# A change to a kernel

A Trainium2 kernel in raw Bass. Each change is traced through the code before it is run; then its result is given, and at the end why.

## The inputs

From the reference program:

~~~python
kernel_name = 'mk_macaron_d1_jaxref_r4_5a853a'
_drawn_inputs = setup_inputs
def setup_inputs(seed: int=0):
    np.random.seed(seed)
    _w = jnp.asarray
    def _L0_attn_setup():
        import jax, jax.numpy as jnp
        import numpy as np
        B, S, D, H = (2, 512, 256, 16)
        HD = D // H
        key = jax.random.key(seed)
        ks = jax.random.split(key, 5)
        return {'x': jax.random.normal(ks[0], (B, S, D), dtype=jnp.float32), 'qkv_w': jax.random.normal(ks[1], (3 * D, D), dtype=jnp.float32) * (1.0 / np.sqrt(D)), 'qkv_b': jax.random.normal(ks[2], (3 * D,), dtype=jnp.float32) * 0.02, 'proj_w': jax.random.normal(ks[3], (D, D), dtype=jnp.float32) * (1.0 / np.sqrt(D)), 'proj_b': jax.random.normal(ks[4], (D,), dtype=jnp.float32) * 0.02}
    _L0_attn_in = _L0_attn_setup()
    def _L0_ffn_setup():
        import jax, jax.numpy as jnp
        import numpy as np
        TOP_K = 4
        CAP_FACTOR = 4
        def swiglu(x, w1, w2, w3):
            return jax.nn.silu(x @ w1) * (x @ w3) @ w2
        key = jax.random.key(seed)
        ks = jax.random.split(key, 8)
        B, S, D, H, E = (2, 512, 256, 128, 32)
        Hs = 2 * H
        sd = lambda *sh: 1.0 / np.sqrt(sh[-2])
        x = jax.random.normal(ks[0], (B, S, D), dtype=jnp.float32)
        Wg = jax.random.normal(ks[1], (D, E), dtype=jnp.float32) * (1.0 / np.sqrt(D))
        W1 = jax.random.normal(ks[2], (E, D, H), dtype=jnp.float32) * (1.0 / np.sqrt(D))
        W3 = jax.random.normal(ks[3], (E, D, H), dtype=jnp.float32) * (1.0 / np.sqrt(D))
        W2 = jax.random.normal(ks[4], (E, H, D), dtype=jnp.float32) * (1.0 / np.sqrt(H))
        Ws1 = jax.random.normal(ks[5], (D, Hs), dtype=jnp.float32) * (1.0 / np.sqrt(D))
        Ws3 = jax.random.normal(ks[6], (D, Hs), dtype=jnp.float32) * (1.0 / np.sqrt(D))
        Ws2 = jax.random.normal(ks[7], (Hs, D), dtype=jnp.float32) * (1.0 / np.sqrt(Hs))
        return {'x': x, 'Wg': Wg, 'W1': W1, 'W2': W2, 'W3': W3, 'Ws1': Ws1, 'Ws2': Ws2, 'Ws3': Ws3}
    _L0_ffn_in = _L0_ffn_setup()
    _d = {'L0_attn_x': _L0_attn_in['x'], 'L0_attn_qkv_w': _L0_attn_in['qkv_w'], 'L0_attn_qkv_b': _L0_attn_in['qkv_b'], 'L0_attn_proj_w': _L0_attn_in['proj_w'], 'L0_attn_proj_b': _L0_attn_in['proj_b'], 'L0_ffn_Wg': _L0_ffn_in['Wg'], 'L0_ffn_W1': _L0_ffn_in['W1'], 'L0_ffn_W2': _L0_ffn_in['W2'], 'L0_ffn_W3': _L0_ffn_in['W3'], 'L0_ffn_Ws1': _L0_ffn_in['Ws1'], 'L0_ffn_Ws2': _L0_ffn_in['Ws2'], 'L0_ffn_Ws3': _L0_ffn_in['Ws3']}
    _x0 = _d['L0_attn_x']
    _d['L0_attn_x'] = jax.random.normal(jax.random.fold_in(jax.random.key(seed), 1), (1, 4096, 256), dtype=_x0.dtype)
    del _x0
    return _d
def setup_inputs(seed=0):
    import zlib
    import numpy as np
    out = dict(_drawn_inputs(seed))
    spreads = {}
    factors = {'L0_attn_proj_b': 3.162}
    for name, (base, spread) in spreads.items():
        noise = np.random.default_rng([zlib.crc32(name.encode()), seed]).standard_normal(out[name].shape)
        drawn = base * np.exp(spread * noise) if base else spread * noise
        out[name] = jnp.asarray(drawn.astype(out[name].dtype))
    for name, factor in factors.items():
        out[name] = (out[name] * factor).astype(out[name].dtype)
    return out
~~~

## The kernel

This version passes the check below. Parts that the changes do not touch are left out, as marked.

~~~python
import numpy as np
import concourse.bass as bass
from concourse import mybir
from contextlib import ExitStack
F32 = mybir.dt.float32
BF16 = mybir.dt.bfloat16
F16 = mybir.dt.float16
I32 = mybir.dt.int32
ACT = mybir.ActivationFunctionType
ALU = mybir.AluOpType
AX = mybir.AxisListType.X
P = 128
T = 4096
D = 256
DC = D // P
NT = T // P
E = 32
# ... lines 18 to 20 left out
TOPK = 4
CAP = 4 * T * TOPK // E
NJ = T * TOPK // P + E
# ... lines 24 to 26 left out
EPS = 1e-5
BLK = 512
NB = T // BLK
TPB = BLK // P
# ... lines 31 to 35 left out
SHIFT_ROW = 2 * HD
# ... lines 37 to 39 left out
HALF_ROWS = P // 2
# ... lines 41 to 49 left out
    def sem(name):
        if name not in made:
            made[name] = nc.alloc_semaphore(f"{stage}_{name}")
        return made[name]
    return sem
class Chain:
    def __init__(self, eng, sem):
        self.eng, self.sem, self.n, self.base = eng, sem, 0, 0
    def mark(self, ins):
        self.n += 1
        ins.then_inc(self.sem, 1)
    def join(self):
        self.eng.wait_ge(self.sem, self.base + self.n)
    def link(self, ins):
        self.mark(ins)
        self.join()
# ... lines 66 to 91 left out
def carried(eng, seen):
    eng.sem_inc(seen, 1)
def has(j, d, count):
    return 0 <= j + d < count if isinstance(j, int) else True
def build(nc, a, out):
    ctx = ExitStack()
    with ctx:
        sem = semaphores(nc, "k", None)
        def sb(name, shape, dt, c=ctx):
            return c.enter_context(nc.sbuf_tensor(name, shape, dt))
        def pb(name, shape, dt, c):
            return c.enter_context(nc.psum_tensor(name, shape, dt))
        def dram(name, shape, dt):
            return nc.dram_tensor(name, shape, dt, kind="Internal").ap()
        xn_d = dram("xn_d", (T, D), F32)
# ... lines 107 to 109 left out
        head_d = dram("head_d", (NB, D, BLK), F32)
        WE = sb("WE", [P, E, WCOLS], F32)
# ... lines 112 to 118 stand in the diff
        spare = spare[:, 2 * NT * D:]
        series_room = spare[:, 0:T // 2]
        norms = series_room[0:NH, :].bitcast(BF16)
        pwt = spare[:, T // 2:T // 2 + DC * D].rearrange("p (c d) -> p c d", c=DC)
        out_bias = spare[:, T // 2 + DC * D:T // 2 + (DC + 1) * D]
        spare = spare[:, T // 2 + (DC + 1) * D:]
        ident = sb("ident", [P, P], F32)
        with nc.Block() as block:
            @block.sync
            def _(sp):
                for b in range(NB):
                    sp.dma_start(X[:, b * TPB:(b + 1) * TPB, :],
                                 a["x"][0][b * BLK:(b + 1) * BLK, :].rearrange("(t p) d -> p t d", p=P))\
                      .then_inc(sem(f"x_in{b}"), 16)
            @block.gpsimd
            def _(pool):
                pool.memset(ident[:, :], 0.0).then_inc(sem("ident0"), 1)
                pool.wait_ge(sem("ident0"), 1)
                pool.affine_select(out=ident[:, :], in_=ident[:, :], compare_op=ALU.not_equal, fill=1.0,
                                   base=0, pattern=[[-1, P]], channel_multiplier=1).then_inc(sem("ident0"), 1)
        with ExitStack() as c:
            heads_sem = semaphores(nc, "a", c)
            query_norm = sb("query_norm", [NH, NB], F32, c)
            key_norm = sb("key_norm", [NH, NB], F32, c)
            key_mean = sb("key_mean", [NH, 1], F32, c)
            safe = sb("safe", [1, 1], I32, c)
# ... lines 145 to 171 stand in the diff
    xn_d, pair_d = env["xn_d"], env["pair_d"]
    with ExitStack() as keep:
        sem = semaphores(nc, f"f{L}", keep)
# ... lines 175 to 182 left out
        with ExitStack() as late:
# ... lines 184 to 186 left out
            route(nc, a, L, sem, sb, pb, X, XNT, WE, env, ident, xn_d, slot_token, tile_expert, pair_slot,
                  slot_key, slot_weight, slot8, room)
            experts(nc, a, L, sem, sb, pb, WE, ident, xn_d, pair_d, slot_token, tile_expert,
                    slot_key, slot_weight, slot8, pair_weight, ws1, ws3, ws2, env)
        if L == 0:
            combine_project(nc, a, sem, sb, pb, X, XNT, pair_d, pair_slot, pair_weight, ws1, ws3, ws2, ident, env)
        else:
            combine(nc, a, L, sem, sb, pb, X, XNT, pair_d, pair_slot, pair_weight, ws1, ws3, ws2, env)
# ... lines 195 to 206 stand in the diff
        A1 = sb(f"A1{L}", [P, NT, E], F32, c)
        M = sb(f"M{L}", [P, NT, E], BF16, c)
        R = sb(f"R{L}", [P, NT + 1, E], BF16, c)
        top8 = sb(f"top8{L}", [P, NT, 8], F32, c)
        row1 = sb(f"row1{L}", [P, NT], F32, c)
        row2 = sb(f"row2{L}", [P, NT], F32, c)
        base = sb(f"base{L}", [P, E], F32, c)
        earlier = sb(f"earlier{L}", [P, P], BF16, c)
# ... lines 215 to 225 left out
        iota_i = sb(f"iota_i{L}", [P, NJ], I32, c)
        iota_h = sb(f"iota_h{L}", [P, NJ], F16, c)
        iota_f = sb(f"iota_f{L}", [P, NJ], F32, c)
        number_i = sb(f"number_i{L}", [P, NT], I32, c)
        number = sb(f"number{L}", [P, NT], F32, c)
# ... lines 231 to 238 left out
        one = sb(f"one{L}", [P, 1], F32, c)
        at_row = room[:, U * D:U * D + TOPK * P].bitcast(F16).rearrange("p (k q) -> p k q", k=2 * TOPK)
        at_tile = sb(f"at_tile{L}", [P, 2 * TOPK, NJ], F16, c)
        tok_f = sb(f"tok_f{L}", [P, NJ], F32, c)
        psT = [pb(f"psT{i}_{L}", [P, DC * P], F32, c) for i in range(2)]
        psL = pb(f"psL{L}", [P, NT * E], F32, c)
# ... lines 245 to 265 stand in the diff
                                      a[w][:, c * P:(c + 1) * P, :].rearrange("e p h -> p e h"))\
# ... lines 267 to 273 stand in the diff
                pool.memset(slot_token[:, NJ:], 0)
                pool.memset(A2[:, NT:, :], 0.0)
# ... lines 276 to 281 left out
                pool.memset(earlier[:, :], 1.0).then_inc(sem("consts"), 1)
                pool.memset(upto[:, :], 1.0).then_inc(sem("consts"), 1)
                pool.memset(R[:, 0, :], 0.0).then_inc(sem("consts"), 1)
                pool.wait_ge(sem("consts"), 3)
                pool.affine_select(out=earlier[:, :], in_=earlier[:, :], compare_op=ALU.is_gt, fill=0.0,
                                   base=0, pattern=[[1, P]], channel_multiplier=-1).then_inc(sem("consts"), 1)
                pool.affine_select(out=upto[:, 0:E], in_=upto[:, 0:E], compare_op=ALU.is_ge, fill=0.0,
                                   base=0, pattern=[[1, E]], channel_multiplier=-1).then_inc(sem("consts"), 1)
                pool.affine_select(out=upto[:, E:2 * E], in_=upto[:, E:2 * E], compare_op=ALU.is_gt, fill=0.0,
# ... lines 291 to 296 stand in the diff
                    pool.wait_ge(sem("row_onehot"), i * 2 + 1)
                    pool.tensor_copy(lo_now[:, :, :], lo_f[:, bass.ds(i * 2, 2), 0:1]).then_inc(sem("row_fetched"), 1)
                    pool.wait_ge(sem("row_fetched"), i + 1)
                    for w in range(2):
                        pool.wait_ge(sem("placed"), i * (2 * TOPK) + (w * TOPK + 1))
                        carried(pool, sem("seen_row"))
                        pool.tensor_scalar(at_row[:, w * TOPK, :], iota_h[:, 0:P], lo_now[:, w, :], None,
# ... lines 304 to 319 stand in the diff
                    for w in range(2):
                        for k in range(TOPK // 2):
                            act.wait_ge(sem("act_onehot"), i * TOPK + (w * (TOPK // 2) + k + 1))
                            act.activation(apart[:, w * (TOPK // 2) + k, :], iota_h[:, 0:P], ACT.Abs, bias=neg_lo[:, bass.ds(i * 2 + w, 1), k + TOPK // 2])\
# ... lines 324 to 330 left out
                               .then_inc(sem("act_onehot"), 1)
# ... lines 332 to 357 stand in the diff
                    w = slice(b * 512, (b + 1) * 512)
                    pe.matmul(psR[:, w], earlier[:, :], Mf[:, w], start=True, stop=False)
                    pe.matmul(psR[:, w], ones[:, :], Rf[:, w], start=False, stop=True)
                pe.matmul(psM[0:E, 0:1], R[:, NT, :], ones[:, 0:1], start=True, stop=True).then_inc(sem("ranked"), 1)
                pe.wait_ge(sem("sized"), 1)
                pe.matmul(psM[:, 64:128], ones[0:E, :], spread[:, :], start=True, stop=True)
                pe.matmul(psM[0:E, 1:2], upto[:, 0:E], tiles_bf[:, :], start=True, stop=True).then_inc(sem("ends"), 1)
                pe.wait_ge(sem("past"), 1)
                pe.matmul(psM[0:1, 128:128 + NJ], ones[0:E, 0:1], past[:, :], start=True, stop=True).then_inc(sem("owners"), 1)
                pe.matmul(psI[:, 0:NJ], zeros[:, :], zrow[:, :], start=True, stop=False)
                pe.sem_inc(sem("placed"), 2 * TOPK)
                for t in range(NT):
                    for k in range(TOPK):
# ... lines 371 to 374 left out
                        elif k >= TOPK // 2:
                            pe.wait_ge(sem("act_onehot"), t * (TOPK // 2) + (k - TOPK // 2) + 1 + TOPK)
                        pe.matmul(psI[:, 0:NJ], at_row[:, b, :], at_tile[:, b, :],
                                  start=False, stop=False, skip_group_check=True).then_inc(sem("placed"), 1)
                pe.matmul(psI[:, 0:NJ], zeros[:, :], zrow[:, :], start=False, stop=True).then_inc(sem("all_placed"), 1)
            @block.vector
# ... lines 381 to 420 stand in the diff
                link(v.tensor_scalar(cnt_i[:, :], cnt_i[:, :], 7, None, ALU.arith_shift_right))
                link(v.tensor_copy(tiles_f[:, :], cnt_i[:, :]))
                mark(v.tensor_copy(tiles_bf[:, :], tiles_f[:, :]))
                join()
                v.tensor_scalar(spread[:, :], upto[:, :], tiles_f[:, :], None, ALU.mult).then_inc(sem("sized"), 1)
                v.wait_ge(sem("ends"), 1)
                link(v.tensor_copy(end_col[:, :], psM[0:E, 1:2]))
                link(v.tensor_scalar(base[:, :], psM[:, 64 + E:64 + 2 * E], float(P), None, ALU.mult))
                v.tensor_scalar(past[:, :], iota_f[0:E, :], end_col[:, :], None, ALU.is_ge).then_inc(sem("past"), 1)
# ... lines 430 to 449 left out
                v.sem_inc(sem("lo_ready"), 1)
# ... lines 451 to 464 left out
def experts(nc, a, L, sem, sb, pb, WE, ident, xn_d, pair_d, slot_token, tile_expert,
            slot_key, slot_weight, slot8, pair_weight, ws1, ws3, ws2, env):
    U = 4
    gathered = [env["sem"](f"gathered{u}") for u in range(U)]
    with ExitStack() as c:
# ... lines 470 to 482 left out
        with nc.Block() as block:
            @block.gpsimd
            def _(pool):
                pool.tensor_copy(index[:, 0, :], slot_token[:, 0:U]).then_inc(sem("indexed"), 1)
                with pool.Fori(0, NJ // (LAPS * U)) as i:
                    for w in range(LAPS):
                        g = i * LAPS + w
                        pool.tensor_copy(index[:, (w + 1) % LAPS, :], slot_token[:, bass.ds((g + 1) * U, U)])\
                            .then_inc(sem("indexed"), 1)
                        pool.wait_ge(sem("indexed"), g + 1)
                        for u in range(U):
                            pool.wait_ge(sem("x_turned"), g * U + (u + 1))
                            carried(pool, sem("index_seen"))
                            pool.indirect_dma_start(xg[:, u, :], None, xn_d,
                                                    bass.IndirectOffsetOnAxis(ap=index[:, w, u:u + 1], axis=0))\
                                .then_inc(gathered[u], 16)
# ... lines 499 to 587 left out
            def _(sp):
                sp.dma_start(ws1, a["Ws1"].rearrange("(c p) h -> p c h", p=P)).then_inc(sem("ws"), 16)
                sp.dma_start(ws3, a["Ws3"].rearrange("(c p) h -> p c h", p=P)).then_inc(sem("ws"), 16)
                sp.dma_start(ws2, a["Ws2"].rearrange("(c p) d -> p c d", p=P)).then_inc(sem("ws"), 16)
                with sp.Fori(0, NJ // U) as i:
                    for u in range(U):
                        j = i * U + u
                        sp.wait_ge(sem("ob_ready"), j + 1)
                        sp.dma_start(pair_d[bass.ds(j * P, P), :], ob[:, u, :]).then_inc(sem(f"stored{u}"), 16)
                for u in range(U):
                    sp.wait_ge(sem(f"stored{u}"), 16 * (1 + NJ // U))
def combine(nc, a, L, sem, sb, pb, X, XNT, pair_d, pair_slot, pair_weight, ws1, ws3, ws2, env):
# ... lines 600 to 602 left out
    y_in = [env["sem"](f"y_in{s}") for s in range(YS)]
    with ExitStack() as c:
# ... lines 605 to 610 left out
        with nc.Block() as block:
            @block.sync
            def _(sp):
                for t in range(NT):
                    sp.wait_ge(sem("y_used"), (t + 1) * TOPK + YS)
                    sp.wait_ge(sem("z_added"), t + 3)
                    sp.dma_start(out[0, t * P:(t + 1) * P, :], X[:, t, :]).then_inc(sem("out"), 16)
                sp.wait_ge(sem("out"), 16 * NT)
            @block.gpsimd
            def _(pool):
                pool.sem_inc(sem("y_used"), YS)
                for t in range(NT):
                    pool.wait_ge(sem("y_used"), (t + 1) * TOPK)
                    carried(pool, sem("seen_pool"))
                    for k in range(TOPK):
                        s = t % AHEAD * TOPK + k
                        pool.indirect_dma_start(Y[:, s, :], None, pair_d,
                                                bass.IndirectOffsetOnAxis(ap=pair_slot[:, t, k:k + 1], axis=0))\
                            .then_inc(y_in[s], 16)
            @block.tensor
            def _(pe):
                def up(b, piece):
                    m, side = piece // 2, piece % 2
                    if side == 0:
# ... lines 635 to 641 stand in the diff
                def down(b, u):
                    if u == 0:
# ... lines 644 to 650 left out
                pe.sem_inc(sem("z_added"), 2)
                pe.sem_inc(sem("s_hid"), HSC)
# ... lines 653 to 660 left out
            def _(act):
                for b in range(NB):
                    for m in range(HSC):
                        act.wait_ge(sem("s_up"), b * HSC + (m + 1))
                        act.wait_ge(sem("s_hid"), b * HSC + (m + 1))
                        act.activation(gate[:, m, :], psA[m][:, :], ACT.Silu).then_inc(sem("s_gate"), 1)
            @block.vector
            def _(v):
# ... lines 669 to 671 left out
                def gathered(t, k):
                    b, s = t // TPB, t % TPB * TOPK + k
                    v.wait_ge(y_in[s], b * 16 + (16 + L * 16 * NT // AHEAD))
                    v.scalar_tensor_tensor(X[:, t, :], Y[:, s, :], pair_weight[:, t, k:k + 1],
                                           X[:, t, :], ALU.mult, ALU.add).then_inc(sem("y_used"), 1)
# ... lines 677 to 694 left out
def attention(nc, a, env):
    sem, sb, pb = env["heads_sem"], env["sb"], env["pb"]
    X, V, ops, spare, ident = env["X"], env["V"], env["ops"], env["spare"], env["ident"]
    part_d, shift_d, head_d = env["part_d"], env["shift_d"], env["head_d"]
    Q, K = [ops[:, 2 * r, :] for r in range(2)], [ops[:, 2 * r + 1, :] for r in range(2)]
# ... lines 700 to 706 stand in the diff
    link(v.scalar_tensor_tensor(span[:, :], square_sum[:, :], float(D), span[:, :], ALU.mult, ALU.add))
    link(v.tensor_scalar(expo_i[:, :], span[:, :].bitcast(I32), 23, None, ALU.arith_shift_right))
    link(v.tensor_copy(expo_f[:, :], expo_i[:, :]))
    link(v.scalar_tensor_tensor(expo_f[:, 0:HB], expo_f[:, HB:], 2.0, expo_f[:, 0:HB], ALU.add, ALU.subtract))
# ... lines 711 to 714 left out
    link(v.tensor_scalar(power[:, 0:HB], expo_f[:, 0:HB], 2.0 ** 23, 127.0 * 2 ** 23, ALU.mult, ALU.add))
# ... lines 716 to 719 left out
def combine_project(nc, a, f_sem, sb, pb, X, XNT, pair_d, pair_slot, pair_weight, ws1, ws3, ws2, ident, env):
    AHEAD = 4
    YS = AHEAD * TOPK
    NE = 2 * D // P
# ... lines 724 to 726 left out
    LAG = TPB + 3
    SLOTS = NT + LAG + 1
    y_in = [env["sem"](f"y_in{s}") for s in range(YS)]
    sem = env["heads_sem"]
# ... lines 731 to 734 left out
    pwt, out_bias = env["pwt"], env["out_bias"]
# ... lines 736 to 743 left out
    with ExitStack() as c:
# ... lines 745 to 748 left out
        stats = sb("astats", [P, NT, 6], F32, c)
        mv = sb("amv", [P, NT, 2], F32, c)
        var = sb("avar", [P, NT], F32, c)
        dev = sb("adev", [P, NT], F32, c)
        rstd = sb("arstd", [P, NT], F32, c)
        xn = sb("axn", [P, TPB, D], F32, c)
# ... lines 755 to 773 left out
        psT = pb("psTa", [P, 2, DC, P], F32, c)
        psQ = [pb(f"psQ{i}", [P, BLK], F32, c) for i in range(QB)]
        psV = pb("psV", [P, D], F32, c)
        with nc.Block() as block:
            @block.sync
            def _(sp):
# ... lines 780 to 787 left out
                for r in range(2):
                    for n in range(2):
                        at = n * HALF_ROWS + SHIFT_ROW
# ... lines 791 to 807 left out
                for e in range(NE):
                    sp.wait_ge(sem(f"part_stored{e}"), 16 * NB)
                sp.wait_ge(sem("zeros_out"), 32)
            @block.gpsimd
            def _(pool):
# ... lines 813 to 823 left out
                pool.sem_inc(f_sem("y_used"), YS)
# ... lines 825 to 833 left out
            def _(pe):
                def up(b, piece):
                    m, side = piece // 2, piece % 2
                    if side == 0 and b * HSC + m >= 1:
                        pe.wait_ge(f_sem("s_gate"), b * HSC + m)
                    if side == 1 and b * HSC + m >= 1:
# ... lines 840 to 846 stand in the diff
                    b, u = t // TPB, t % TPB
                    if u == 0:
# ... lines 849 to 855 left out
                def turn(b, pair):
                    pe.wait_ge(sem("xn_ready"), b * TPB + 2 * pair + 2)
                    if 2 * b + pair >= 1:
                        pe.wait_ge(sem("xnt_ready"), 2 * b + pair)
                    for u in range(2):
                        for c in range(DC):
                            last = pe.transpose(psT[:, u, c, :], xn[:, 2 * pair + u, c * P:(c + 1) * P], ident[:, :])
                    last.then_inc(sem("turned"), 1)
                def value(b, u):
                    t = b * TPB + u
                    pe.wait_ge(sem("xnt_ready"), 2 * b + u // 2 + 1)
# ... lines 867 to 877 left out
                def query_key(b, e):
                    ps = bank(b, e)
                    pe.wait_ge(sem("xnt_ready"), 2 * b + 2)
# ... lines 881 to 884 left out
                def measure(b):
                    for n in range(2):
                        ps = bank(b, NE + n)
# ... lines 888 to 891 left out
                        last.then_inc(sem("measured"), 1)
# ... lines 893 to 932 left out
            def _(act):
# ... lines 934 to 938 left out
                def turned(b, pair):
                    act.wait_ge(sem("turned"), 2 * b + pair + 1)
# ... lines 941 to 944 left out
                                   psT[:, :, :, :], ACT.Copy).then_inc(sem("xnt_ready"), 1)
# ... lines 946 to 950 left out
                        act.wait_ge(sem("measured"), 2 * (b - 1) + e // 2 + 1)
# ... lines 952 to 972 left out
                        act.wait_ge(sem("var"), b + 1)
                        act.activation(dev[:, b * TPB:(b + 1) * TPB], var[:, b * TPB:(b + 1) * TPB], ACT.Sqrt).then_inc(sem("dev"), 1)
# ... lines 975 to 995 left out
            def _(v):
# ... lines 997 to 1013 left out
                def measured(t):
                    v.bn_stats(stats[:, t, :], X[:, t, :]).then_inc(sem("stats"), 1)
                    v.wait_ge(sem("stats"), t + 1)
                    v.bn_aggr(mv[:, t, :], stats[:, t, :]).then_inc(sem("aggregated"), 1)
                def normalised(b):
                    w = slice(b * TPB, (b + 1) * TPB)
                    v.wait_ge(sem("dev"), b + 1)
                    v.reciprocal(rstd[:, w], dev[:, w]).then_inc(sem("rstd"), 1)
                    v.wait_ge(sem("rstd"), b + 1)
# ... lines 1023 to 1025 left out
                            v.wait_ge(sem("turned"), 2 * (b - 1) + u // 2 + 1)
                        v.tensor_scalar(xn[:, u, :], X[:, t, :], mv[:, t, 0:1], rstd[:, t:t + 1],
                                        ALU.subtract, ALU.mult).then_inc(sem("xn_ready"), 1)
# ... lines 1029 to 1037 left out
                        v.wait_ge(sem("measured"), 2 * b + n + 1)
# ... lines 1039 to 1063 left out
                        v.wait_ge(sem("aggregated"), s + 1)
                        v.tensor_scalar(var[:, w], mv[:, w, 1], EPS, None, ALU.add).then_inc(sem("var"), 1)
# ... lines 1066 to 1089 left out
            def _(v):
                own = Chain(v, sem("dve_b"))
                own.mark(v.tensor_reduce(far[:, :], key_norm[:, :], AX, ALU.max))
                own.link(v.tensor_reduce(long[:, :], query_norm[:, :], AX, ALU.max))
                v.tensor_scalar(far[:, :], far[:, :], 1.1 / 4, None, ALU.mult).then_inc(sem("far"), 1)
                v.tensor_scalar(low[:, :], long[:, :], key_mean[:, :], 1.1, ALU.mult, ALU.mult).then_inc(sem("far"), 1)
                v.wait_ge(sem("bounded"), 2)
                v.tensor_tensor(worst[:, :], most[:, :], below[:, :], ALU.add).then_inc(sem("worst"), 1)
                v.wait_ge(sem("worst_row"), 1)
                own.link(v.tensor_reduce(worst1[:, :], psF[:, :], AX, ALU.max))
                own.link(v.tensor_scalar(safe[:, :], worst1[:, :], LIMIT, None, ALU.is_le))
            @block.scalar
            def _(act):
                act.wait_ge(sem("far"), 2)
                act.activation(most[:, :], long[:, :], ACT.Sqrt, scale=far[:, :]).then_inc(sem("bounded"), 1)
                act.activation(below[:, :], low[:, :], ACT.Sqrt).then_inc(sem("bounded"), 1)
                act.activation(shift[:, :], norms, ACT.Sqrt, scale=far[:, :]).then_inc(sem("shifts"), 1)
            @block.tensor
            def _(pe):
                pe.wait_ge(sem("worst"), 1)
                pe.transpose(psF[:, :], worst[:, :], ident[0:NH, 0:NH]).then_inc(sem("worst_row"), 1)
            @block.sync
            def _(sp):
                sp.wait_ge(sem("shifts"), 1)
                sp.dma_start(shift_d[1], shift[:, :]).then_inc(sem("shift_out"), 16)
                sp.wait_ge(sem("shift_out"), 16)
def head_parts(sp, dst, base, part_d, first, order, signal, tokens=slice(0, T)):
    for row, part in zip((0, HD, LAST_ROW), order):
        sp.dma_start(dst[base + row:base + row + HD, tokens], part_d[part, bass.ds(first, HD), tokens]).then_inc(signal, 16)
def load_parts(sp, Qr, Kr, part_d, pair, signal, tokens=slice(0, T)):
# ... lines 1120 to 1123 left out
def load_shift(sp, Qr, shift_d, pair, signal):
    for n in range(2):
        at = n * HALF_ROWS + SHIFT_ROW
# ... lines 1127 to 1140 left out
            def _(sp):
                ok = sp.value_load(safe[0:1, 0:1], min_val=0, max_val=1)
                with sp.If(ok < 1):
                    with sp.Fori(0, NH) as h:
                        sp.wait_ge(sem("x_free"), h + 1)
                        carried(sp, sem("x_seen_sp"))
                        head_parts(sp, ops[:, 0, :], 0, part_d, h * HD, (0, 1, 0), sem("x_ops"))
                        head_parts(sp, ops[:, 1, :], 0, part_d, h * HD + D, (0, 0, 1), sem("x_ops"))
                        sp.wait_ge(sem("x_split"), h + 1)
                        carried(sp, sem("x_seen_sp"))
                        sp.dma_start(shift_d[:, bass.ds(h, 1), :].rearrange("a h (t p) -> (h t) a p", p=P), parts[:, :, :])\
                          .then_inc(sem("x_shift"), 16)
                        sp.wait_ge(sem("x_shift"), h * 16 + 16)
                        carried(sp, sem("x_seen_sp"))
# ... lines 1155 to 1202 left out
def attend(nc, sem, sb, pb, Q, K, V, X, RB, series_room, room, out_bias, part_d, shift_d,
# ... lines 1204 to 1234 left out
    with ExitStack() as c:
# ... lines 1236 to 1239 left out
        inverse = part[1][:, 0:BLK]
# ... lines 1241 to 1248 left out
        with nc.Block() as block:
# ... lines 1250 to 1275 left out
            def _(sp):
# ... lines 1277 to 1282 left out
                def body(r2, last):
                    for r in range(2):
                        for q in range(QG):
# ... lines 1286 to 1288 left out
                            for j in range(4):
                                at = 2 * q + j // 2
# ... lines 1291 to 1300 left out
            def _(pe):
                pe.wait_ge(sem("value_ones"), 8)
                pe.sem_inc(sem("pv"), CREDIT)
                def score(ps, g, v):
# ... lines 1305 to 1307 left out
                    at = (2 * q + j // 2) * BLK
                    return pe.matmul(ps, K[r][rows, kt * P:(kt + 1) * P], Q[r][rows, at:at + BLK], start=True, stop=True)
                def scores(r2, m):
# ... lines 1311 to 1314 left out
                        pe.wait_ge(sem("exped"), r2 * BODY + (m - HELD + 1))
# ... lines 1316 to 1331 left out
                        pe.wait_ge(sem("exped"), r2 * BODY + (g * CHUNKS + 2 * kt + 2))
# ... lines 1333 to 1375 left out
            def _(act):
                def body(r2, last):
                    for m in range(BODY):
                        n, half = m // 2, m % 2
                        act.wait_ge(sem("scored"), r2 * BODY + (m + 1))
                        if half == 0:
                            act.wait_ge(sem("pv"), r2 * (BOTH * KT) + weighed((n - RING) // KEPT, (n - RING) % KEPT))
                        act.activation(probs[n % RING][:, half * 2 * BLK:(half + 1) * 2 * BLK], psS[m % HELD][:, :], ACT.Exp,
                                       scale=SCALE).then_inc(sem("exped"), 1)
                rounds(act, body)
            @block.vector
            def _(v):
# ... lines 1388 to 1462 left out
                def inverted(r2, g, h):
                    w = slice(h * (BLK // 2), (h + 1) * (BLK // 2))
                    v.reciprocal(inverse[:, w], sums[:, w]).then_inc(sem("inverted"), 1)
                v.sem_inc(sem("o_stored"), 16 * 4)
                v.sem_inc(sem("o_out"), 1)
                v.sem_inc(sem("d_read"), 1)
# ... lines 1469 to 1472 left out
                def body(r2, last):
                    for g in range(BOTH):
# ... lines 1475 to 1492 left out
                        v.stream_shuffle(inverse, inverse, SPREAD).then_inc(sem("inverted"), 1)
                        v.wait_ge(sem("inverted"), now * 3 + 3)
                        v.tensor_tensor(sums[:, :], sums[:, :], inverse, ALU.mult).then_inc(sem("weighted"), 1)
# ... lines 1496 to 1529 stand in the diff
def kernel(**inputs):
# ... lines 1531 to 1541 left out
~~~

## The check

Each version is built for the chip and then run in the instruction-level simulator with its race detector on. The run must end, and the outputs must be finite and agree with the reference within bounds. A version can fail by a data race, a semaphore race, a deadlock, NaN or inf, wrong values, a read of memory that it has not written, or a refusal by the build. The simulator fills memory that was never written with NaN and refuses most reads of bytes that still belong to an earlier tile.

## Change 1, to the kernel above

~~~diff
--- before.py
+++ after.py
@@ -112,7 +112,7 @@
         RA = sb("RA", [P, NT * D], F32)
         RB = sb("RB", [P, NT * D], F32)
         X = RA[:, :].rearrange("p (t d) -> p t d", t=NT)
-        XNT = RB[:, :].rearrange("p (c t) -> p c t", c=DC)
+        XNT = RB[:, :].rearrange("p (b c q) -> p b c q", b=NB, c=DC)
         spare = WE[:, :, :].rearrange("p e w -> p (e w)")
         V = spare[:, 0:NT * D].rearrange("p (t d) -> p t d", t=NT)
         ops = spare[:, NT * D:2 * NT * D].bitcast(F16).rearrange("p (n t) -> p n t", n=4)
@@ -145,27 +145,6 @@
             ffn(nc, a, 0, locals())
             attention(nc, a, locals())
         ffn(nc, a, 1, locals())
-def normalise_stats(v, link, X, stats, mean, rstd, tmp, var, act_sem, sqrt_sem, between=None, loaded=None):
-    for b in range(NB):
-        if loaded is not None:
-            v.wait_ge(loaded(f"x_in{b}"), 16)
-        for t in range(b * TPB, (b + 1) * TPB):
-            v.bn_stats(stats[:, t, :], X[:, t, :]).then_inc(act_sem, 1)
-        if b == NB // 2 - 1 and between is not None:
-            between()
-    v.wait_ge(act_sem, NT)
-    link(v.tensor_tensor(mean[:, :], stats[:, :, 1], stats[:, :, 4], ALU.add))
-    link(v.tensor_tensor(tmp[:, :], stats[:, :, 1], stats[:, :, 4], ALU.subtract))
-    link(v.tensor_scalar(mean[:, :], mean[:, :], 0.5, None, ALU.mult))
-    link(v.tensor_scalar(tmp[:, :], tmp[:, :], 0.5, None, ALU.mult))
-    link(v.tensor_tensor(tmp[:, :], tmp[:, :], tmp[:, :], ALU.mult))
-    link(v.tensor_tensor(var[:, :], stats[:, :, 2], stats[:, :, 5], ALU.add))
-    link(v.tensor_scalar(var[:, :], var[:, :], 1.0 / D, None, ALU.mult))
-    link(v.tensor_tensor(var[:, :], var[:, :], tmp[:, :], ALU.add))
-    link(v.tensor_scalar(var[:, :], var[:, :], EPS, None, ALU.add))
-    v.sem_inc(sqrt_sem, 1)
-    v.wait_ge(sqrt_sem, 2)
-    link(v.reciprocal(rstd[:, :], tmp[:, :]))
 def ffn(nc, a, L, env):
     sb, pb = env["sb"], env["pb"]
     X, XNT, WE, ident = env["X"], env["XNT"], env["WE"], env["ident"]
@@ -195,12 +174,18 @@
 def route(nc, a, L, sem, sb, pb, X, XNT, WE, env, ident, xn_d, slot_token, tile_expert, pair_slot,
           A2, TW, slot8, room):
     U = 4
+    GT = 8
+    LATER = 6
+    LOGITS = LATER + 2
+    SOFTMAX = GT + LOGITS
+    SLOTS = NT - GT + SOFTMAX + 5
+    hd, pwt, head_d = XNT, env["pwt"], env["head_d"]
     with ExitStack() as c:
         stats = sb(f"stats{L}", [P, NT, 6], F32, c)
-        mean = sb(f"mean{L}", [P, NT], F32, c)
+        mv = sb(f"mv{L}", [P, NT, 2], F32, c)
         rstd = sb(f"rstd{L}", [P, NT], F32, c)
         var = sb(f"var{L}", [P, NT], F32, c)
-        tmp = sb(f"tmp{L}", [P, NT], F32, c)
+        dev = sb(f"dev{L}", [P, NT], F32, c)
         wg = sb(f"wg{L}", [P, DC, E], F32, c)
         xn = room[:, 0:U * D].rearrange("p (u d) -> p u d", u=U)
         SC = sb(f"SC{L}", [P, NT, E], F32, c)
@@ -245,21 +230,27 @@
         psR = pb(f"psR{L}", [P, NT * E], F32, c)
         psI = pb(f"psI{L}", [P, 512], F32, c)
         psM = pb(f"psM{L}", [P, 512], F32, c)
+        psP = [psI[:, 0:D], psM[:, 0:D], psR[:, 0:D], psR[:, 512:512 + D]]
         def by_tile(ap):
             return ap.rearrange("p (t e) -> p t e", e=E)
         def over_experts(ap):
-            return ap.unsqueeze(2).to_broadcast([P, NT, E])
+            return ap.unsqueeze(2).to_broadcast([P, GT, E])
+        def group(n):
+            return slice(n * GT, (n + 1) * GT)
+        def softmax_slot(s):
+            n, at = (s - SOFTMAX) // GT, (s - SOFTMAX) % GT
+            return (n, at) if 0 <= n < NT // GT and at < 5 else None
         with nc.Block() as block:
             @block.sync
             def _(sp):
                 sp.dma_start(wg[:, :, :], a["Wg"].rearrange("(c p) e -> p c e", p=P)).then_inc(sem("wg"), 16)
-                for u in range(U):
-                    sp.sem_inc(sem(f"xn_stored{u}"), 16)
-                with sp.Fori(0, NT // U) as i:
-                    for u in range(U):
-                        t = i * U + u
-                        sp.wait_ge(sem("xn_ready"), t + 1)
-                        sp.dma_start(xn_d[bass.ds(t * P, P), :], xn[:, u, :]).then_inc(sem(f"xn_stored{u}"), 16)
+                if L == 1:
+                    for b in range(NB):
+                        sp.dma_start(hd[:, b, :, :], head_d[b, :, :].rearrange("(c p) q -> p c q", p=P))\
+                          .then_inc(sem(f"hd{b}"), 16)
+                for t in range(NT):
+                    sp.wait_ge(sem("xn_ready"), t + 1)
+                    sp.dma_start(xn_d[t * P:(t + 1) * P, :], xn[:, t % U, :]).then_inc(sem(f"xn_stored{t % U}"), 16)
                 for c in range(DC):
                     for n, w in enumerate(("W1", "W3")):
                         sp.dma_start(WE[:, :, (2 * c + n) * H:(2 * c + n + 1) * H],
@@ -267,7 +258,7 @@
                           .then_inc(sem("we_in"), 16)
                 sp.dma_start(WE[:, :, DC * 2 * H:], a["W2"].rearrange("e h d -> h e d")).then_inc(sem("we_in"), 16)
                 for u in range(U):
-                    sp.wait_ge(sem(f"xn_stored{u}"), 16 * (1 + NT // U))
+                    sp.wait_ge(sem(f"xn_stored{u}"), 16 * (NT // U))
             @block.gpsimd
             def _(pool):
                 own = Chain(pool, sem("pool"))
@@ -291,6 +282,13 @@
                                    base=0, pattern=[[1, E]], channel_multiplier=-1).then_inc(sem("consts"), 1)
                 pool.iota(iota_i[:, :], pattern=[[1, NJ]], base=0, channel_multiplier=0).then_inc(sem("consts"), 1)
                 pool.iota(number_i[:, :], pattern=[[P, NT]], base=-T // 2, channel_multiplier=1).then_inc(sem("consts"), 1)
+                for t in range(NT):
+                    pool.wait_ge(sem("rstd"), t // TPB + 1)
+                    if t >= U:
+                        pool.wait_ge(sem("turned"), t - U + 1)
+                        pool.wait_ge(sem(f"xn_stored{t % U}"), 16 * (t // U))
+                    pool.tensor_scalar(xn[:, t % U, :], X[:, t, :], mv[:, t, 0:1], rstd[:, t:t + 1],
+                                       ALU.subtract, ALU.mult).then_inc(sem("xn_ready"), 1)
                 pool.wait_ge(sem("lo_ready"), 1)
                 pool.sem_inc(sem("row_onehot"), 1)
                 with pool.Fori(0, NT // 2) as i:
@@ -304,16 +302,20 @@
                                            ALU.is_equal).then_inc(sem("row_onehot"), 1)
             @block.scalar
             def _(act):
-                act.wait_ge(sem("sqrt"), 1)
-                act.activation(tmp[:, :], var[:, :], ACT.Sqrt).then_inc(sem("sqrt"), 1)
-                with act.Fori(0, NT // U) as i:
-                    for u in range(U):
-                        t = i * U + u
-                        act.wait_ge(sem("turned"), t + 1 + U)
-                        act.activation(XNT[:, :, bass.ds(t * P, P)], psT[u % 2][:, :].rearrange("p (c t) -> p c t", c=DC), ACT.Copy)\
-                           .then_inc(sem("xnt_ready"), 1)
-                act.wait_ge(sem("shifted"), 1)
-                act.activation(SC[:, :, :], SC[:, :, :], ACT.Exp).then_inc(sem("exped"), 1)
+                for s in range(SLOTS):
+                    t = s - LATER
+                    if 0 <= t < NT:
+                        act.wait_ge(sem("turned"), t + 1)
+                        act.activation(XNT[:, t // TPB, :, t % TPB * P:(t % TPB + 1) * P],
+                                       psT[t % 2][:, :].rearrange("p (c t) -> p c t", c=DC), ACT.Copy).then_inc(sem("xnt_ready"), 1)
+                    if s < NT and s % TPB == TPB - 1:
+                        w = slice(s - TPB + 1, s + 1)
+                        act.wait_ge(sem("var"), s // TPB + 1)
+                        act.activation(dev[:, w], var[:, w], ACT.Sqrt).then_inc(sem("dev"), 1)
+                    if softmax_slot(s) is not None and softmax_slot(s)[1] == 0:
+                        n = softmax_slot(s)[0]
+                        act.wait_ge(sem("shifted"), n + 1)
+                        act.activation(SC[:, group(n), :], SC[:, group(n), :], ACT.Exp).then_inc(sem("exped"), 1)
                 act.wait_ge(sem("lo_ready"), 1)
                 act.sem_inc(sem("act_onehot"), TOPK)
                 with act.Fori(0, NT // 2) as i:
@@ -332,26 +334,36 @@
             @block.tensor
             def _(pe):
                 pe.wait_ge(sem("wg"), 16)
-                pe.sem_inc(sem("turned"), U)
-                def turn(t, u):
+                def project(t):
+                    b, u = t // TPB, t % TPB
+                    if u == 0:
+                        pe.wait_ge(sem(f"hd{b}"), 16)
+                    if t >= 4:
+                        pe.wait_ge(sem("p_added"), t - 3)
+                    for c in range(DC):
+                        last = pe.matmul(psP[t % 4], hd[:, b, c, u * P:(u + 1) * P], pwt[:, c, :],
+                                         start=(c == 0), stop=(c == DC - 1))
+                    last.then_inc(sem("projected"), 1)
+                def turn(t):
                     pe.wait_ge(sem("xn_ready"), t + 1)
                     if t >= 2:
                         pe.wait_ge(sem("xnt_ready"), t - 1)
                     for c in range(DC):
-                        last = pe.transpose(psT[u % 2][:, c * P:(c + 1) * P], xn[:, u, c * P:(c + 1) * P], ident[:, :])
+                        last = pe.transpose(psT[t % 2][:, c * P:(c + 1) * P], xn[:, t % U, c * P:(c + 1) * P], ident[:, :])
                     last.then_inc(sem("turned"), 1)
                 def logits(t):
                     pe.wait_ge(sem("xnt_ready"), t + 1)
                     for c in range(DC):
-                        last = pe.matmul(psL[:, t * E:(t + 1) * E], XNT[:, c, t * P:(t + 1) * P], wg[:, c, :],
+                        last = pe.matmul(psL[:, t * E:(t + 1) * E], XNT[:, t // TPB, c, t % TPB * P:(t % TPB + 1) * P], wg[:, c, :],
                                          start=(c == 0), stop=(c == DC - 1))
                     last.then_inc(sem("routed"), 1)
-                for t in range(NT):
-                    turn(t, t % U)
-                    if t >= 2:
-                        logits(t - 2)
-                logits(NT - 2)
-                logits(NT - 1)
+                for s in range(NT + LOGITS):
+                    if L == 1 and s < NT:
+                        project(s)
+                    if 0 <= s - LATER < NT:
+                        turn(s - LATER)
+                    if 0 <= s - LOGITS < NT:
+                        logits(s - LOGITS)
                 pe.wait_ge(sem("masked"), 1)
                 Mf, Rf = M[:, :, :].rearrange("p t e -> p (t e)"), R[:, 0:NT, :].rearrange("p t e -> p (t e)")
                 for b in range(NT * E // 512):
@@ -381,40 +393,67 @@
             def _(v):
                 own = Chain(v, sem("dve"))
                 link, mark, join = own.link, own.mark, own.join
-                normalise_stats(v, link, X, stats, mean, rstd, tmp, var, sem("stats"), sem("sqrt"),
-                                loaded=env["sem"] if L == 0 else None)
-                with v.Fori(0, NT // U) as i:
-                    for u in range(U):
-                        t = i * U + u
-                        v.wait_ge(sem("turned"), t + 1)
-                        v.wait_ge(sem(f"xn_stored{u}"), i * 16 + 16)
-                        v.tensor_scalar(xn[:, u, :], X[:, t, :], mean[:, bass.ds(t, 1)], rstd[:, bass.ds(t, 1)],
-                                        ALU.subtract, ALU.mult).then_inc(sem("xn_ready"), 1)
-                v.wait_ge(sem("consts"), 8)
-                mark(v.tensor_copy(iota_f[:, :], iota_i[:, :]))
-                mark(v.tensor_copy(iota_h[:, :], iota_i[:, :]))
-                mark(v.tensor_copy(number[:, :], number_i[:, :]))
-                v.wait_ge(sem("routed"), NT)
-                link(v.tensor_reduce(row1[:, :], by_tile(psL[:, :]), AX, ALU.max))
-                v.tensor_tensor(SC[:, :, :], by_tile(psL[:, :]), over_experts(row1[:, :]), ALU.subtract)\
-                 .then_inc(sem("shifted"), 1)
-                v.wait_ge(sem("exped"), 1)
-                link(v.tensor_reduce(row2[:, :], SC[:, :, :], AX, ALU.add))
-                link(v.reciprocal(row2[:, :], row2[:, :]))
-                link(v.tensor_tensor(SC[:, :, :], SC[:, :, :], over_experts(row2[:, :]), ALU.mult))
-                for t in range(NT):
-                    mark(v.max(top8[:, t, :], SC[:, t, :]))
-                join()
-                link(v.memset(top8[:, :, TOPK:], -1.0))
-                for t in range(NT):
-                    mark(v.match_replace(A1[:, t, :], top8[:, t, :], SC[:, t, :], -2.0))
-                join()
-                link(v.tensor_scalar(M[:, :, :], A1[:, :, :], -1.5, None, ALU.is_lt))
-                for t in range(NT):
-                    last = v.tensor_tensor(R[:, t + 1, :], R[:, t, :], M[:, t, :], ALU.add)
-                    if t < NT - 1:
-                        link(last)
-                last.then_inc(sem("masked"), 1)
+                def measured(t):
+                    if L == 0 and t % TPB == 0:
+                        v.wait_ge(env["sem"](f"x_in{t // TPB}"), 16)
+                    if L == 1:
+                        v.wait_ge(sem("projected"), t + 1)
+                        v.tensor_tensor(X[:, t, :], psP[t % 4], X[:, t, :], ALU.add).then_inc(sem("p_added"), 1)
+                        v.wait_ge(sem("p_added"), t + 1)
+                    v.bn_stats(stats[:, t, :], X[:, t, :]).then_inc(sem("stats"), 1)
+                    v.wait_ge(sem("stats"), t + 1)
+                    v.bn_aggr(mv[:, t, :], stats[:, t, :]).then_inc(sem("aggregated"), 1)
+                def variance(b):
+                    w = slice(b * TPB, (b + 1) * TPB)
+                    v.wait_ge(sem("aggregated"), (b + 1) * TPB)
+                    v.tensor_scalar(var[:, w], mv[:, w, 1], EPS, None, ALU.add).then_inc(sem("var"), 1)
+                def inverse(b):
+                    w = slice(b * TPB, (b + 1) * TPB)
+                    v.wait_ge(sem("dev"), b + 1)
+                    v.reciprocal(rstd[:, w], dev[:, w]).then_inc(sem("rstd"), 1)
+                def chosen(n, at):
+                    w = group(n)
+                    scores = by_tile(psL[:, n * GT * E:(n + 1) * GT * E])
+                    if at == 0:
+                        v.wait_ge(sem("routed"), (n + 1) * GT)
+                        link(v.tensor_reduce(row1[:, w], scores, AX, ALU.max))
+                        v.tensor_tensor(SC[:, w, :], scores, over_experts(row1[:, w]), ALU.subtract).then_inc(sem("shifted"), 1)
+                    elif at == 1:
+                        v.wait_ge(sem("exped"), n + 1)
+                        link(v.tensor_reduce(row2[:, w], SC[:, w, :], AX, ALU.add))
+                        link(v.reciprocal(row2[:, w], row2[:, w]))
+                        link(v.tensor_tensor(SC[:, w, :], SC[:, w, :], over_experts(row2[:, w]), ALU.mult))
+                    elif at == 2:
+                        for t in range(n * GT, (n + 1) * GT):
+                            mark(v.max(top8[:, t, :], SC[:, t, :]))
+                        join()
+                        link(v.memset(top8[:, w, TOPK:], -1.0))
+                    elif at == 3:
+                        for t in range(n * GT, (n + 1) * GT):
+                            mark(v.match_replace(A1[:, t, :], top8[:, t, :], SC[:, t, :], -2.0))
+                        join()
+                        link(v.tensor_scalar(M[:, w, :], A1[:, w, :], -1.5, None, ALU.is_lt))
+                    else:
+                        for t in range(n * GT, (n + 1) * GT):
+                            last = v.tensor_tensor(R[:, t + 1, :], R[:, t, :], M[:, t, :], ALU.add)
+                            if t < NT - 1:
+                                link(last)
+                            else:
+                                last.then_inc(sem("masked"), 1)
+                for s in range(SLOTS):
+                    if s < NT:
+                        measured(s)
+                        if s % TPB == TPB - 1:
+                            variance(s // TPB)
+                    if s >= TPB + 1 and (s - TPB - 1) % TPB == 0 and (s - TPB - 1) // TPB < NB:
+                        inverse((s - TPB - 1) // TPB)
+                    if s == GT:
+                        v.wait_ge(sem("consts"), 8)
+                        mark(v.tensor_copy(iota_f[:, :], iota_i[:, :]))
+                        mark(v.tensor_copy(iota_h[:, :], iota_i[:, :]))
+                        mark(v.tensor_copy(number[:, :], number_i[:, :]))
+                    if softmax_slot(s) is not None:
+                        chosen(*softmax_slot(s))
                 v.wait_ge(sem("ranked"), 1)
                 link(v.tensor_scalar(cnt_f[:, :], psM[0:E, 0:1], float(CAP), float(P - 1), ALU.min, ALU.add))
                 link(v.tensor_copy(cnt_i[:, :], cnt_f[:, :]))
@@ -635,7 +674,7 @@
                         pe.wait_ge(sem("s_hid"), b * HSC + (m + 1))
                     ps, w = ((psA, ws1), (psB, ws3))[side]
                     for c in range(DC):
-                        last = pe.matmul(ps[m][:, :], w[:, c, m * P:(m + 1) * P], XNT[:, c, b * BLK:(b + 1) * BLK],
+                        last = pe.matmul(ps[m][:, :], w[:, c, m * P:(m + 1) * P], XNT[:, b, c, :],
                                          start=(c == 0), stop=(c == DC - 1))
                     if side == 1:
                         last.then_inc(sem("s_up"), 1)
@@ -700,7 +739,6 @@
     bound_shift(nc, sem, sb, pb, ident, env["norms"], env["query_norm"], env["key_norm"], env["key_mean"], env["safe"], shift_d)
     exact_shift(nc, sem, sb, pb, ident, env["safe"], part_d, shift_d)
     attend(nc, sem, sb, pb, Q, K, V, X, env["RB"], env["series_room"], spare, env["out_bias"], part_d, shift_d, head_d)
-    project_out(nc, sem, sb, pb, X, env["RB"], env["pwt"], head_d)
 def balance_weights(v, link, raw, bias, square_sum, span, expo_i, expo_f, power, scaled):
     HB = 2 * D // P // 2
     link(v.tensor_tensor(span[:, :], bias[:, :], bias[:, :], ALU.mult))
@@ -840,7 +878,7 @@
                         pe.wait_ge(f_sem("s_hid"), b * HSC + m)
                     ps, w = ((psA, ws1), (psB, ws3))[side]
                     for c in range(DC):
-                        last = pe.matmul(ps[:, :], w[:, c, m * P:(m + 1) * P], XNT[:, c, b * BLK:(b + 1) * BLK],
+                        last = pe.matmul(ps[:, :], w[:, c, m * P:(m + 1) * P], XNT[:, b, c, :],
                                          start=(c == 0), stop=(c == DC - 1))
                     last.then_inc(f_sem("s_up"), 1)
                 def down(t):
@@ -1496,34 +1534,6 @@
                         if more:
                             read(r2, g + 1, 3)
                 rounds(v, body)
-def project_out(nc, sem, sb, pb, X, RB, pwt, head_d):
-    hd = RB[:, :].rearrange("p (b c q) -> p b c q", b=NB, c=DC)
-    with ExitStack() as c:
-        psP = [pb(f"psP{i}", [P, D], F32, c) for i in range(8)]
-        with nc.Block() as block:
-            @block.sync
-            def _(sp):
-                for b in range(NB):
-                    sp.dma_start(hd[:, b, :, :], head_d[b, :, :].rearrange("(c p) q -> p c q", p=P))\
-                      .then_inc(sem(f"hd{b}"), 16)
-            @block.vector
-            def _(v):
-                for t in range(NT):
-                    v.wait_ge(sem("projected"), t + 1)
-                    v.tensor_tensor(X[:, t, :], psP[t % 8][:, :], X[:, t, :], ALU.add).then_inc(sem("p_out"), 1)
-                v.wait_ge(sem("p_out"), NT)
-            @block.tensor
-            def _(pe):
-                for t in range(NT):
-                    b, u = t // TPB, t % TPB
-                    if u == 0:
-                        pe.wait_ge(sem(f"hd{b}"), 16)
-                    if t >= 8:
-                        pe.wait_ge(sem("p_out"), t - 7)
-                    for c in range(DC):
-                        last = pe.matmul(psP[t % 8][:, :], hd[:, b, c, u * P:(u + 1) * P], pwt[:, c, :],
-                                         start=(c == 0), stop=(c == DC - 1))
-                    last.then_inc(sem("projected"), 1)
 NAMES = {"x": "L0_attn_x", "qkv_w": "L0_attn_qkv_w", "qkv_b": "L0_attn_qkv_b", "proj_w": "L0_attn_proj_w",
          "proj_b": "L0_attn_proj_b", "Wg": "L0_ffn_Wg", "W1": "L0_ffn_W1", "W2": "L0_ffn_W2", "W3": "L0_ffn_W3",
          "Ws1": "L0_ffn_Ws1", "Ws2": "L0_ffn_Ws2", "Ws3": "L0_ffn_Ws3"}
~~~

### Trace

1. Hunks in order.
 - Build: `XNT` changes from `(c t)` to `(b c q)` over `RB`.
 - `normalise_stats` is removed, and with it the `sqrt` semaphore.
 - Route head: adds `GT=8`, `LATER=6`, `LOGITS=8`, `SOFTMAX=16`, `SLOTS=45`, `hd = XNT`, `pwt`, `head_d`; `mean` becomes `mv`, `tmp` becomes `dev`.
 - Route helpers: `psP` over `psI`, `psM` and both halves of `psR`; `group` and `softmax_slot`.
 - Sync: `hd` loads for L=1; the xn stores are unrolled and their seed dropped.
 - Pool: takes over normalisation of `xn`.
 - Scalar: one slot loop of copy, Sqrt and Exp by group.
 - Tensor: `project`, `turn`, `logits` in one loop; `turned` seed dropped.
 - Vector: `measured`, `variance`, `inverse`, `chosen`.
 - `up` in both combines: new `XNT` indexing.
 - `project_out` and its call are removed.

2. Layout. The new writer is `XNT[:, t // TPB, :, t % TPB * P:...]`, and `logits` reads the same indices. `up` reads `XNT[:, b, c, :]`, 512 tokens, as before. `RB` holds 32*256 = 8192 elements = 8*2*512. The printed uses agree. Parts of `combine_project` (lines 736-743, 941-943) are left out and are not guessed at.

3. Could `hd` be overwritten before it is read, since it is `XNT` in L=1? The copy for tile t waits `turned` t+1, which follows `xn_ready` t+1, where Pool waits `rstd` t//4+1. That reciprocal follows `dev`, `var` and `aggregated` of the whole block, each of whose tiles waited `projected`. The whole of hd block b is read before any write to it. Closed.

4. Could the W1 load destroy `pwt`, which lies inside `WE`? The WE loads stand on sync after `sp.wait_ge(sem("xn_ready"), t + 1)` for t=31. That value needs `rstd` 8, hence `aggregated` 32, hence `projected` 32. The reads are complete by then. `head_d` and `RB` are used after attend's block, as `project_out` used them. No printed line writes `WE` between attention and the route.

5. Pool and the xn slots. t=0..3 are free. At t=4 Pool waits `turned` 1 and `xn_stored0` 16; at t=31, `turned` 28 and `xn_stored3` 16*7 = 112. The tail waits 16*8 = 128, and each slot has eight stores. A slot's second store cannot be issued before its first completed, because Pool waited for it, so each semaphore has one DMA in flight. `turned` without its seed is waited as t+1 by ScalarE, which agrees. Pool's operands are all SBUF: `X`, `mv`, `rstd`, `xn`.

6. Is there a cycle in the slots (L=1)? At step s, PE needs `p_added` s-3 (vector slot s-4), then `xn_ready` s-5. For s=6: tile 0 needs `rstd` 1, set at vector slot 5, which needs `projected` 6 (PE step 5) and `dev` 1 (scalar slot 3, no copy yet). For s=16: `turn(10)` needs `rstd` 3 from vector slot 13, whose `dev` 3 comes from scalar slot 11, which first needs `turned` 6 from PE step 11. Vector slot 16 waits `routed` 8, given at PE step 15; scalar slot 16 then waits `shifted` 1; vector slot 17 waits `exped` 1. Before that, scalar slot 16 needs `turned` 11 from PE step 16, which needs only `p_added` 13. The last group starts at slot 40, with `routed` 32 from PE step 39, and ends at slot 44 of 45. No cycle.

7. VectorE dependencies. `bn_aggr` follows a wait on `stats`, `variance` on `aggregated`, and `inverse` on `dev`. In `chosen`, each read after write is linked or joined; the subtract after the row1 reduce is linked, and SC after Exp waits `exped` n+1. `R[:, 0, :]` is cleared under `consts`, waited for 8 at slot 8; 3 memsets, 3 selects and 2 iotas make 8. The `R` chain is linked except at t=31, which raises `masked`. Closed.

8. `psP`. `psI` and `psM` have 512 columns each, so one bank each; `psR` has 1024, and its pieces begin at 0 and 512, so separate banks. Project t waits `p_added` t-3, so bank t%4 has been read by VectorE before it is rewritten. Ranking writes `psR` only after `masked`. Four distinct banks, with each reuse ordered.

9. `psL`. It is [P, 1024] fp32, two banks of 512 columns. Group n reads `psL[:, n * GT * E:(n + 1) * GT * E]`, 256 columns: groups 0 and 1 share the first bank, 2 and 3 the second. Formerly VectorE waited `routed` NT before any read, so PE had finished with the bank. Now it waits `routed` (n+1)*8. Does anything hold `logits(8)`, columns 256:288, until the group 0 reads finish?

10. `logits(8)` runs at PE step 16. Its waits there and before: `xnt_ready` 9 (tile 8), `turn(10)` on `xn_ready` 11, and for L=1 `hd4` and `p_added` 13. `xn_ready` 11 needs `rstd` 3, from vector slot 13. `xnt_ready` 9 comes from scalar slot 14, ahead of the scalar wait on `shifted` 1. None depends on vector slot 16. In the other direction, the reduce and the subtract wait only for `routed` 8. So after `logits(7)`, PE's matmuls for tile 8 onwards and VectorE's two reads of columns 0:256 are unordered, in the same bank and in all four quadrants.

11. Do they meet in time? Both reads take 256 PSUM elements per partition, and they begin after `measured(16)`. Pool starts tile 8 once `rstd` 3 is set at slot 13, and `logits(8)` follows about three Pool instructions later, near vector slot 16. Overlap is plausible in either layer. The bytes are disjoint, but the Trainium skill's PSUM page states that PE writing and VectorE reading one bank and quadrant collide even at disjoint columns, that the chip does not arbitrate, and that guarding must be by bank. Group 2 against `logits(24)` repeats this in the second bank, where the latest VectorE signal that `logits(24)` needs is `rstd` 7 from vector slot 29, ahead of slot 32. This is an open fault.

12. Remaining places. Each logits accumulation closes before the next begins, so `start` clearing the bank's bits harms no open sum, and the data of group 0 survives. SBUF grows by 128 bytes per partition for `mv`. The ScalarE switches between Sqrt and Exp cost only table loads.

13. Forecast. The one fault found is the unordered PE write and VectorE read in a bank of `psL`. It is reached first in layer 0. It counts only if the checker judges by bank rather than by byte; by byte everything traced is ordered, and the riskiest new access would then be `hd` aliased with `XNT`, closed by Pool's wait on `rstd`. A PSUM bank conflict is the likelier result.

Verdict before the run: it fails with a data race (chance of passing: 37 in 100).

### Result

The version failed with a data race.

~~~text
PsumBankConflict: PSUM bank conflict (core 0): DVE READ(psL0) and the earlier PE WRITE(psL0) both use PSUM bank 2, partitions 0-31, and nothing orders them: the earlier instruction is PE instruction #40 and engine DVE is only synchronized with PE instructions through #36.
Prior Instruction I-578 :  PE Matmult out=[dt.float32@psL0_set+256:[[1024, 128], [1, 32]]] in=[dt.float32@wg0_set+32:[[64, 128], [1, 32]], dt.float32@RB_set+2560:[[8192, 128], [1, 128]]] start_tensor_calc=False stop_tensor_calc=True tile_size=(128, 128) tile_position=(0, 0)  update:S[f0_routed]++1
Current Instruction I-1175 : DVE TensorReduce wait:S[f0_routed]>=8 out=[dt.float32@row10_set:[[32, 128], [1, 8]]] in=[dt.float32@psL0_set:[[1024, 128], [32, 8], [1, 32]]] op=AluOpType.max axis=AxisListType.X  update:S[f0_dve]++1
~~~

## Trying a fix

Step 9 raised this and steps 10 and 11 judged it. DVE's reduce waits `f0_routed` >= 8, which covers PE instruction #36; instruction #40 is the second half of `logits(8)`, at `psL0` column 256. It shares bank 2 with columns 0:256. `GT = 16` makes each group one whole bank.

~~~diff
--- before.py
+++ after.py
@@ -175,5 +175,5 @@
           A2, TW, slot8, room):
     U = 4
-    GT = 8
+    GT = 16
     LATER = 6
     LOGITS = LATER + 2
~~~

A group is now 512 columns, one bank, and its reads wait `routed` 16 or 32, after every write there. `SOFTMAX` becomes 24 and `SLOTS` stays 45; the groups take slots 24-28 and 40-44. Vector slot 24's `routed` 16 needs only PE step 23, and vector slot 25's `exped` 1 needs scalar slot 24 and PE step 24, so no cycle appears. The risk left is a hidden fault in layer 1 or in left-out lines that index `XNT`. Chance of passing: 84 in 100.

The patched version passed the check.

The run confirms that two groups of 16 tiles, one whole bank each, clear the conflict and end without a deadlock; the patched version was not run on a chip. It cures the fault: every matmul into a bank precedes the group's `routed` wait. It gives up two of the four groups: the first softmax starts at slot 24, not 16, and the `consts` wait moves from slot 8 to 16. By the printed waits, PE could instead wait for `shifted` 1 before `logits(8)` and `shifted` 3 before `logits(24)`, which orders both reads of groups 0 and 2 and keeps four groups; that version was not run.

## Why change 1 failed

The deciding rule, in the message and the Trainium skill's PSUM page, goes by bank and partitions, not by bytes. That page reports wrong reads on trn2 even at disjoint columns, so on a chip the reads could return wrong values, with the collision error raised, if the accesses overlap in time. Before the change `v.wait_ge(sem("routed"), NT)` kept every read of `psL` behind the last logits matmul.

The trace in hindsight. The forecast was right. Steps 9 and 10 decided it. Step 6 is false in "which needs only `p_added` 13": PE step 16 also waits `xn_ready` 11 and `xnt_ready` 9 in `turn(10)`, and `hd4` in `project(16)`. Step 10 is too wide in "tile 8 onwards": `logits(10)` follows `turn(12)`, whose `rstd` 4 comes from vector slot 17, after the linked reduce, so only tiles 8 and 9 are unordered with that reduce. Step 13's doubt about bank or byte is settled: bank. The run of the failing version stopped before the second-bank case of step 11; the patched version has no such case, since no group shares a bank. Step 2 left `combine_project` open on unprinted lines, and the patched version passed with them as they are.

To carry over. When a read of a PSUM tile that waited for all of its matmuls is split into groups, check by bank and quadrant, not by column, whether the next group's matmuls can write the bank still being read.
